# Reworked TensorE waits that guard reuse of PSUM banks in the last slots of the layer-1 encoder pipeline (`output`, `turn_norm2`, `up`, `down`)

A Trainium2 kernel in raw Bass, reviewed for correctness before it was run.

## The reference

~~~python
import numpy as np
import jax
import jax.numpy as jnp
def _softmax(x, axis=-1):
    return jax.nn.softmax(x, axis=axis)
def _gelu(x):
    return jax.nn.gelu(x, approximate=True)
def _silu(x):
    return jax.nn.silu(x)
def _sigmoid(x):
    return jax.nn.sigmoid(x)
def _layernorm(x, axis=-1, eps=1e-05):
    m = jnp.mean(x, axis=axis, keepdims=True)
    v = jnp.var(x, axis=axis, keepdims=True)
    return (x - m) / jnp.sqrt(v + eps)
def _scatter_add(tgt, idx, src, axis=0):
    return tgt.at[idx].add(src)
def _segment_sum(src, seg, n):
    return jax.ops.segment_sum(src, seg, n)
kernel_name = 'mk_seq_postln_d2_jaxref_r8_ee975c'
def setup_inputs(seed: int=0):
    np.random.seed(seed)
    _w = jnp.asarray
    def _L0_attn_setup():
        import jax, jax.numpy as jnp
        import numpy as np
        B, T, D = (2, 256, 128)
        H = 16
        DH = D // H
        EPS = 1e-06
        def _feature_map(x):
            return jax.nn.elu(x) + 1.0
        key = jax.random.key(seed)
        ks = jax.random.split(key, 9)
        s = 0.02
        return {'x': jax.random.normal(ks[0], (B, T, D), dtype=jnp.float32), 'Wq': jax.random.normal(ks[1], (D, D), dtype=jnp.float32) * s, 'bq': jnp.zeros((D,), dtype=jnp.float32), 'Wk': jax.random.normal(ks[2], (D, D), dtype=jnp.float32) * s, 'bk': jnp.zeros((D,), dtype=jnp.float32), 'Wv': jax.random.normal(ks[3], (D, D), dtype=jnp.float32) * s, 'bv': jnp.zeros((D,), dtype=jnp.float32), 'Wo': jax.random.normal(ks[4], (D, D), dtype=jnp.float32) * s, 'bo': jnp.zeros((D,), dtype=jnp.float32)}
    _L0_attn_in = _L0_attn_setup()
    def _L0_ffn_setup():
        import jax, jax.numpy as jnp
        import numpy as np
        TOPK = 8
        NUM_EXPERTS = 64
        FFN = 384
        CAPACITY = 160
        def _swiglu(x, w1, w2):
            h = x @ w1.T
            x1, x2 = jnp.split(h, 2, axis=-1)
            return x1 * jax.nn.silu(x2) @ w2.T
        key = jax.random.key(seed)
        ks = jax.random.split(key, 6)
        B, S, H = (1, 64, 128)
        scale = 0.02
        return {'hidden_states': jax.random.normal(ks[0], (B, S, H), jnp.float32), 'wg': jax.random.normal(ks[1], (NUM_EXPERTS, H), jnp.float32) * scale, 'shared_w1': jax.random.normal(ks[2], (2 * FFN, H), jnp.float32) * scale, 'shared_w2': jax.random.normal(ks[3], (H, FFN), jnp.float32) * scale, 'expert_w1': jax.random.normal(ks[4], (NUM_EXPERTS, 2 * FFN, H), jnp.float32) * scale, 'expert_w2': jax.random.normal(ks[5], (NUM_EXPERTS, H, FFN), jnp.float32) * scale}
    _L0_ffn_in = _L0_ffn_setup()
    def _L1_attn_setup():
        import math
        import jax, jax.numpy as jnp
        import numpy as np
        B, T, D, H, L = (8, 256, 128, 16, 4)
        DK = D // H
        EPS_LN = 1e-05
        EPS_ATTN = 1e-06
        def _layernorm(x, scale, bias):
            mu = jnp.mean(x, axis=-1, keepdims=True)
            var = jnp.mean(jnp.square(x - mu), axis=-1, keepdims=True)
            return (x - mu) * jax.lax.rsqrt(var + EPS_LN) * scale + bias
        def _sinusoidal_pos_emb(t, d):
            half = d // 2
            freq = jnp.exp(jnp.arange(half, dtype=jnp.float32) * (-math.log(10000.0) / (half - 1)))
            pos = (jnp.arange(t, dtype=jnp.float32) + 1.0)[:, None] * freq[None, :]
            return jnp.concatenate([jnp.sin(pos), jnp.cos(pos)], axis=-1)
        def _linear_attention(q, k, v):
            qp = jax.nn.elu(q) + 1.0
            kp = jax.nn.elu(k) + 1.0
            kv = jnp.einsum('bshd,bshm->bhmd', kp, v)
            ksum = jnp.sum(kp, axis=1)
            z = 1.0 / (jnp.einsum('blhd,bhd->blh', qp, ksum) + EPS_ATTN)
            return jnp.einsum('blhd,bhmd,blh->blhm', qp, kv, z)
        def _encoder_layer(x, Wq, bq, Wk, bk, Wv, bv, Wo, bo, W1, b1, W2, b2, ln1_s, ln1_b, ln2_s, ln2_b):
            b, t, d = x.shape
            h = _layernorm(x, ln1_s, ln1_b)
            q = (h @ Wq + bq).reshape(b, t, H, DK)
            k = (h @ Wk + bk).reshape(b, t, H, DK)
            v = (h @ Wv + bv).reshape(b, t, H, DK)
            attn = _linear_attention(q, k, v).reshape(b, t, d)
            x = x + (attn @ Wo + bo)
            h = _layernorm(x, ln2_s, ln2_b)
            h = jax.nn.relu(h @ W1 + b1) @ W2 + b2
            return x + h
        key = jax.random.key(seed)
        ks = jax.random.split(key, 8)
        w = lambda k, shape: jax.random.normal(k, shape, dtype=jnp.float32) * 0.02
        return {'x_in': jax.random.normal(ks[0], (B, T, D), dtype=jnp.float32), 'Wq': w(ks[1], (L, D, D)), 'bq': jnp.zeros((L, D), jnp.float32), 'Wk': w(ks[2], (L, D, D)), 'bk': jnp.zeros((L, D), jnp.float32), 'Wv': w(ks[3], (L, D, D)), 'bv': jnp.zeros((L, D), jnp.float32), 'Wo': w(ks[4], (L, D, D)), 'bo': jnp.zeros((L, D), jnp.float32), 'W1': w(ks[5], (L, D, 4 * D)), 'b1': jnp.zeros((L, 4 * D), jnp.float32), 'W2': w(ks[6], (L, 4 * D, D)), 'b2': jnp.zeros((L, D), jnp.float32), 'ln1_s': jnp.ones((L, D), jnp.float32), 'ln1_b': jnp.zeros((L, D), jnp.float32), 'ln2_s': jnp.ones((L, D), jnp.float32), 'ln2_b': jnp.zeros((L, D), jnp.float32), 'lnf_s': jnp.ones((D,), jnp.float32), 'lnf_b': jnp.zeros((D,), jnp.float32)}
    _L1_attn_in = _L1_attn_setup()
    def _L1_ffn_setup():
        import jax, jax.numpy as jnp
        import numpy as np
        CAPACITY_RATIO = 0.75
        key = jax.random.key(seed)
        k1, k2, k3 = jax.random.split(key, 3)
        B, L, D = (4, 1024, 128)
        x = jax.random.normal(k1, (B, L, D), dtype=jnp.float32)
        w_router = jax.random.normal(k2, (D,), dtype=jnp.float32) * 0.02
        w_block = jax.random.normal(k3, (D, D), dtype=jnp.float32) * 0.02
        return {'x': x, 'w_router': w_router, 'w_block': w_block}
    _L1_ffn_in = _L1_ffn_setup()
    _d = {'L0_attn_x': _L0_attn_in['x'], 'L0_attn_Wq': _L0_attn_in['Wq'], 'L0_attn_bq': _L0_attn_in['bq'], 'L0_attn_Wk': _L0_attn_in['Wk'], 'L0_attn_bk': _L0_attn_in['bk'], 'L0_attn_Wv': _L0_attn_in['Wv'], 'L0_attn_bv': _L0_attn_in['bv'], 'L0_attn_Wo': _L0_attn_in['Wo'], 'L0_attn_bo': _L0_attn_in['bo'], 'L0_ffn_wg': _L0_ffn_in['wg'], 'L0_ffn_shared_w1': _L0_ffn_in['shared_w1'], 'L0_ffn_shared_w2': _L0_ffn_in['shared_w2'], 'L0_ffn_expert_w1': _L0_ffn_in['expert_w1'], 'L0_ffn_expert_w2': _L0_ffn_in['expert_w2'], 'L1_attn_Wq': _L1_attn_in['Wq'], 'L1_attn_bq': _L1_attn_in['bq'], 'L1_attn_Wk': _L1_attn_in['Wk'], 'L1_attn_bk': _L1_attn_in['bk'], 'L1_attn_Wv': _L1_attn_in['Wv'], 'L1_attn_bv': _L1_attn_in['bv'], 'L1_attn_Wo': _L1_attn_in['Wo'], 'L1_attn_bo': _L1_attn_in['bo'], 'L1_attn_W1': _L1_attn_in['W1'], 'L1_attn_b1': _L1_attn_in['b1'], 'L1_attn_W2': _L1_attn_in['W2'], 'L1_attn_b2': _L1_attn_in['b2'], 'L1_attn_ln1_s': _L1_attn_in['ln1_s'], 'L1_attn_ln1_b': _L1_attn_in['ln1_b'], 'L1_attn_ln2_s': _L1_attn_in['ln2_s'], 'L1_attn_ln2_b': _L1_attn_in['ln2_b'], 'L1_attn_lnf_s': _L1_attn_in['lnf_s'], 'L1_attn_lnf_b': _L1_attn_in['lnf_b'], 'L1_ffn_w_router': _L1_ffn_in['w_router'], 'L1_ffn_w_block': _L1_ffn_in['w_block']}
    _x0 = _d['L0_attn_x']
    _d['L0_attn_x'] = jax.random.normal(jax.random.fold_in(jax.random.key(seed), 1), (8, 256, 128), dtype=_x0.dtype)
    del _x0
    return _d
def reference(L0_attn_x, L0_attn_Wq, L0_attn_bq, L0_attn_Wk, L0_attn_bk, L0_attn_Wv, L0_attn_bv, L0_attn_Wo, L0_attn_bo, L0_ffn_wg, L0_ffn_shared_w1, L0_ffn_shared_w2, L0_ffn_expert_w1, L0_ffn_expert_w2, L1_attn_Wq, L1_attn_bq, L1_attn_Wk, L1_attn_bk, L1_attn_Wv, L1_attn_bv, L1_attn_Wo, L1_attn_bo, L1_attn_W1, L1_attn_b1, L1_attn_W2, L1_attn_b2, L1_attn_ln1_s, L1_attn_ln1_b, L1_attn_ln2_s, L1_attn_ln2_b, L1_attn_lnf_s, L1_attn_lnf_b, L1_ffn_w_router, L1_ffn_w_block):
    def _L0_attn_ref(x, Wq, bq, Wk, bk, Wv, bv, Wo, bo):
        import jax, jax.numpy as jnp
        import numpy as np
        B, T, D = (2, 256, 128)
        H = 16
        DH = D // H
        EPS = 1e-06
        def _feature_map(x):
            return jax.nn.elu(x) + 1.0
        b, t, d = x.shape
        q = (x @ Wq.T + bq).reshape(b, t, H, DH).transpose(0, 2, 1, 3)
        k = (x @ Wk.T + bk).reshape(b, t, H, DH).transpose(0, 2, 1, 3)
        v = (x @ Wv.T + bv).reshape(b, t, H, DH).transpose(0, 2, 1, 3)
        q = _feature_map(q)
        k = _feature_map(k)
        kv = jnp.einsum('bhtd,bhte->bhtde', k, v)
        kv_cum = jnp.cumsum(kv, axis=2)
        numerator = jnp.einsum('bhtd,bhtde->bhte', q, kv_cum)
        k_cum = jnp.cumsum(k, axis=2)
        denominator = jnp.einsum('bhtd,bhtd->bht', q, k_cum)
        denominator = jnp.maximum(denominator, EPS)[..., None]
        out = numerator / denominator
        out = out.transpose(0, 2, 1, 3).reshape(b, t, d)
        return out @ Wo.T + bo
    def _L0_ffn_ref(hidden_states, wg, shared_w1, shared_w2, expert_w1, expert_w2):
        import jax, jax.numpy as jnp
        import numpy as np
        TOPK = 8
        NUM_EXPERTS = 64
        FFN = 384
        CAPACITY = 160
        def _swiglu(x, w1, w2):
            h = x @ w1.T
            x1, x2 = jnp.split(h, 2, axis=-1)
            return x1 * jax.nn.silu(x2) @ w2.T
        B, S, H = hidden_states.shape
        T = B * S
        x = hidden_states.reshape(T, H)
        shared_out = _swiglu(x, shared_w1, shared_w2)
        logits = x.astype(jnp.float32) @ wg.T
        gates = jax.nn.softmax(logits, axis=-1)
        w_topk, idx_topk = jax.lax.top_k(gates, TOPK)
        denom = jnp.maximum(w_topk.sum(-1, keepdims=True), jnp.finfo(jnp.float32).eps)
        w_topk = w_topk / denom
        A = T * TOPK
        flat_e = idx_topk.reshape(A)
        flat_w = w_topk.reshape(A)
        flat_t = jnp.repeat(jnp.arange(T), TOPK)
        order = jnp.argsort(flat_e)
        se, st, sw = (flat_e[order], flat_t[order], flat_w[order])
        counts = jnp.zeros(NUM_EXPERTS, jnp.int32).at[flat_e].add(1)
        starts = jnp.cumsum(counts) - counts
        rank = jnp.arange(A) - starts[se]
        valid = rank < CAPACITY
        buf = jnp.zeros((NUM_EXPERTS, CAPACITY, H), x.dtype).at[se, rank].set(x[st], mode='drop')
        h = jnp.einsum('ech,efh->ecf', buf, expert_w1)
        x1, x2 = jnp.split(h, 2, axis=-1)
        out = jnp.einsum('ecf,ehf->ech', x1 * jax.nn.silu(x2), expert_w2)
        y = out[se, jnp.clip(rank, 0, CAPACITY - 1)]
        y = jnp.where(valid[:, None], y * sw[:, None].astype(y.dtype), 0.0)
        combined = jnp.zeros((T, H), x.dtype).at[st].add(y)
        return (shared_out + combined).reshape(B, S, H)
    def _L1_attn_ref(x_in, Wq, bq, Wk, bk, Wv, bv, Wo, bo, W1, b1, W2, b2, ln1_s, ln1_b, ln2_s, ln2_b, lnf_s, lnf_b):
        import math
        import jax, jax.numpy as jnp
        import numpy as np
        B, T, D, H, L = (8, 256, 128, 16, 4)
        DK = D // H
        EPS_LN = 1e-05
        EPS_ATTN = 1e-06
        def _layernorm(x, scale, bias):
            mu = jnp.mean(x, axis=-1, keepdims=True)
            var = jnp.mean(jnp.square(x - mu), axis=-1, keepdims=True)
            return (x - mu) * jax.lax.rsqrt(var + EPS_LN) * scale + bias
        def _sinusoidal_pos_emb(t, d):
            half = d // 2
            freq = jnp.exp(jnp.arange(half, dtype=jnp.float32) * (-math.log(10000.0) / (half - 1)))
            pos = (jnp.arange(t, dtype=jnp.float32) + 1.0)[:, None] * freq[None, :]
            return jnp.concatenate([jnp.sin(pos), jnp.cos(pos)], axis=-1)
        def _linear_attention(q, k, v):
            qp = jax.nn.elu(q) + 1.0
            kp = jax.nn.elu(k) + 1.0
            kv = jnp.einsum('bshd,bshm->bhmd', kp, v)
            ksum = jnp.sum(kp, axis=1)
            z = 1.0 / (jnp.einsum('blhd,bhd->blh', qp, ksum) + EPS_ATTN)
            return jnp.einsum('blhd,bhmd,blh->blhm', qp, kv, z)
        def _encoder_layer(x, Wq, bq, Wk, bk, Wv, bv, Wo, bo, W1, b1, W2, b2, ln1_s, ln1_b, ln2_s, ln2_b):
            b, t, d = x.shape
            h = _layernorm(x, ln1_s, ln1_b)
            q = (h @ Wq + bq).reshape(b, t, H, DK)
            k = (h @ Wk + bk).reshape(b, t, H, DK)
            v = (h @ Wv + bv).reshape(b, t, H, DK)
            attn = _linear_attention(q, k, v).reshape(b, t, d)
            x = x + (attn @ Wo + bo)
            h = _layernorm(x, ln2_s, ln2_b)
            h = jax.nn.relu(h @ W1 + b1) @ W2 + b2
            return x + h
        b, t, d = x_in.shape
        x = math.sqrt(d) * x_in + _sinusoidal_pos_emb(t, d)[None, :, :]
        for i in range(L):
            x = _encoder_layer(x, Wq[i], bq[i], Wk[i], bk[i], Wv[i], bv[i], Wo[i], bo[i], W1[i], b1[i], W2[i], b2[i], ln1_s[i], ln1_b[i], ln2_s[i], ln2_b[i])
        return _layernorm(x, lnf_s, lnf_b)
    def _L1_ffn_ref(x, w_router, w_block):
        import jax, jax.numpy as jnp
        import numpy as np
        CAPACITY_RATIO = 0.75
        B, L, D = x.shape
        k = max(1, int(L * CAPACITY_RATIO))
        scores = jnp.einsum('bld,d->bl', x, w_router)
        _, top_idx = jax.lax.top_k(scores, k)
        selected = jnp.take_along_axis(x, top_idx[:, :, None], axis=1)
        processed = jax.nn.gelu(jnp.einsum('bkd,de->bke', selected, w_block))
        batch_idx = jnp.arange(B)[:, None]
        out = x.at[batch_idx, top_idx].set(processed)
        return out
    x = L0_attn_x
    x = _layernorm(x + _L0_attn_ref(x, L0_attn_Wq, L0_attn_bq, L0_attn_Wk, L0_attn_bk, L0_attn_Wv, L0_attn_bv, L0_attn_Wo, L0_attn_bo), axis=-1)
    x = _layernorm(x + _L0_ffn_ref(x, L0_ffn_wg, L0_ffn_shared_w1, L0_ffn_shared_w2, L0_ffn_expert_w1, L0_ffn_expert_w2), axis=-1)
    x = _layernorm(x + _L1_attn_ref(x, L1_attn_Wq, L1_attn_bq, L1_attn_Wk, L1_attn_bk, L1_attn_Wv, L1_attn_bv, L1_attn_Wo, L1_attn_bo, L1_attn_W1, L1_attn_b1, L1_attn_W2, L1_attn_b2, L1_attn_ln1_s, L1_attn_ln1_b, L1_attn_ln2_s, L1_attn_ln2_b, L1_attn_lnf_s, L1_attn_lnf_b), axis=-1)
    x = _layernorm(x + _L1_ffn_ref(x, L1_ffn_w_router, L1_ffn_w_block), axis=-1)
    return x
_drawn_inputs = setup_inputs
def setup_inputs(seed=0):
    import zlib
    import numpy as np
    out = dict(_drawn_inputs(seed))
    spreads = {'L0_attn_bq': (0.0, 0.8),
     'L0_attn_bk': (0.0, 0.8),
     'L0_attn_bv': (0.0, 0.393),
     'L0_attn_bo': (0.0, 0.1),
     'L1_attn_bq': (0.0, 2.0),
     'L1_attn_bk': (0.0, 2.0),
     'L1_attn_bv': (0.0, 0.8),
     'L1_attn_bo': (0.0, 0.8),
     'L1_attn_b1': (0.0, 0.8),
     'L1_attn_b2': (0.0, 0.8),
     'L1_attn_ln1_s': (1.0, 0.6),
     'L1_attn_ln1_b': (0.0, 0.8),
     'L1_attn_ln2_s': (1.0, 0.6),
     'L1_attn_ln2_b': (0.0, 0.8),
     'L1_attn_lnf_s': (1.0, 0.2),
     'L1_attn_lnf_b': (0.0, 0.1)}
    factors = {'L0_attn_Wq': 8.0,
     'L0_attn_Wk': 8.0,
     'L0_attn_Wv': 6.142,
     'L0_ffn_wg': 8.0,
     'L0_ffn_shared_w1': 5.2,
     'L0_ffn_shared_w2': 5.007,
     'L0_ffn_expert_w1': 8.0,
     'L0_ffn_expert_w2': 8.0,
     'L1_attn_Wq': 22.897,
     'L1_attn_Wk': 8.0,
     'L1_attn_Wv': 8.0,
     'L1_attn_Wo': 8.0,
     'L1_attn_W1': 8.0,
     'L1_attn_W2': 7.76}
    for name, (base, spread) in spreads.items():
        noise = np.random.default_rng([zlib.crc32(name.encode()), seed]).standard_normal(out[name].shape)
        drawn = base * np.exp(spread * noise) if base else spread * noise
        out[name] = jnp.asarray(drawn.astype(out[name].dtype))
    for name, factor in factors.items():
        out[name] = (out[name] * factor).astype(out[name].dtype)
    return out
~~~

## The kernel before

This version failed with a data race:

~~~text
PsumBankConflict: PSUM bank conflict (core 0): PE WRITE(bank5) and the earlier DVE READ(bank5) both use PSUM bank 5, partitions 0-31, and nothing orders them: the earlier instruction is DVE instruction #1175 and engine PE is only synchronized with DVE instructions through #1174. Two engines may not access one 2048-byte PSUM bank within the same 32-partition quadrant at the same time, reads included and whether or not their bytes overlap (here partitions 0-127 on DVE and 0-127 on PE): the bank is one single-ported RAM per partition and the hardware does not arbitrate. On trn2 the NEFF runs to completion and NRT reports TRAINIUM_NC_ERROR_TYPE_PSUM_COLLISION (NRT_EXEC_COMPLETED_WITH_ERR, code 1004), a colliding read can return corrupted data and a colliding Activation or DVE write is mostly dropped; measured for every pairing of a PE write, an Activation read or write and a DVE read or write in one block, clean across quadrants and across banks. Order the two with a semaphore wait, or put them on different banks. (neuron-cc's scheduler fences such pairs, in a pass concourse does not run; Tile serializes the accesses to each PSUM bank.)
Prior Instruction I-5202 : DVE TensorTensor wait:S[plus_b2]>=15 out=[dt.float32@shared_set+1024:[[2048, 128], [1, 512]]] in=[dt.float32@bank5_set:[[512, 128], [1, 512]], dt.float32@x1t_set+1024:[[2048, 128], [1, 512]]] op=AluOpType.add  update:S[x_ready]++1
[cut]
~~~

Parts that the change does not touch are left out, as marked.

~~~python
from contextlib import ExitStack
import numpy as np
import concourse.bass as bass
from concourse import mybir
ALU = mybir.AluOpType
ACT = mybir.ActivationFunctionType
AX = mybir.AxisListType
F32 = mybir.dt.float32
F16 = mybir.dt.float16
I32 = mybir.dt.int32
U32 = mybir.dt.uint32
P = 128
D = 128
BATCH, SEQ = 8, 256
TOK = BATCH * SEQ
TILES = TOK // P
GT = 4
GROUP = GT * P
GROUPS = TOK // GROUP
HEADS, DH = 16, 8
NE, TOPK, CAP, FFN = 64, 8, 160, 384
FB = FFN // P
EG = 8
NEG = NE // EG
RA, RB = 16, 10
LAYERS, FF = 4, 512
FFB = FF // P
KEEP = int(SEQ * 0.75)
ARENA = 22528
EPS_LN, EPS_ATTN = 1e-5, 1e-6
ROUTED = D + NE
SKIP = 65536
C_ID, C_BLK, C_HEAD, C_SEL, C_TRI, C_ONES, C_PE, C_EXP, C_TOK, C_RESET = 0, 128, 256, 272, 528, 656, 784, 1040, 1048, 1064
C_BEFORE = C_RESET + GROUP
C_ALL = C_BEFORE + 2 * SEQ
# ... lines 36 to 74 left out
def program(nc, cst, xt0, xr0, l0w, l0p, bo0, l0s, ew, l1w, l1p, l1r, fin_r, mod_w, out):
    with ExitStack() as ctx:
        def sb(name, shape, dt=F32):
            return ctx.enter_context(nc.sbuf_tensor(name, [P] + shape, dt))
        sems = {}
        def sem(name):
            if name not in sems:
                sems[name] = ctx.enter_context(nc.semaphore(name))
            return sems[name]
        bank = [ctx.enter_context(nc.psum_tensor(f"bank{i}", [P, 512], F32)) for i in range(8)]
        dispatch_dram = nc.dram_tensor("dispatch_rows", [TOK, ROUTED], F32).ap()
        returned_dram = nc.dram_tensor("returned_rows", [TOK * TOPK, D], F32).ap()
        C = sb("consts", [C_ALL])
# ... lines 88 to 96 left out
        def carve(parts, at=0):
            made = {}
            for name, shape, dt in parts:
                n = int(np.prod(shape))
                words = n if dt != F16 else n // 2
                a = arena[:, at:at + words]
                if dt != F32:
# ... lines 104 to 112 left out
        A = carve([("xt", (TOK,), F32), ("w", (2 * P + DH * P + P,), F32),
# ... lines 114 to 117 left out
        T = carve([("an", (GROUPS, GROUP), F32), ("ant", (GROUPS, GROUP), F32), ("xs", (GROUPS, GROUP), F32)],
# ... lines 119 to 127 left out
        NORMS = {"first": (0, 0), "combine": (0, GROUPS), "final": (0, 2 * GROUPS),
# ... lines 129 to 148 left out
        TE = TILES * NE
        R = carve([("a", (TILES, NEG * RA * EG), F16), ("b", (2 * RB, TE), F16), ("mask", (TE,), F16), ("mask_ei", (TE,), F16),
                   ("upto_ei", (TE,), F16), ("place", (TE,), F16), ("token", (TE,), F16), ("ai", (TE,), F16),
                   ("bi", (TE,), F16), ("here", (TE,), F16)])
        Z = 2 * D + 1
        LW, LP = 12 * P, 9
        at_relu = ARENA - (2 * FFB * GROUP + 2 * TOPK * D)
        B = carve([("h", (GROUPS, GT, D), F32), ("ht", (GROUPS, GROUP), F32), ("q", (GROUPS, GROUP), F32),
                   ("z", (GROUPS, GT * Z), F32), ("kp", (GROUPS, GT, D), F32), ("eq", (2, GROUP), F32),
                   ("ek", (2, GT, D), F32), ("kvm", (GROUPS, 2 * (D + HEADS)), F32)])
        B.update(carve([("relu", (2, FFB, GROUP), F32)], at_relu))
        layer_cols = sb("layer_cols", [LAYERS, LP])
        bq_up = sb("bq_up", [LAYERS])
        den1, rden1 = sb("den1", [2, GT, HEADS]), sb("rden1", [2, GT, HEADS])
        E = carve([("got", (2, RB, ROUTED), F32), ("xt", (2, EG, RB * RA), F32), ("yt", (2, RB, P), F32),
# ... lines 164 to 218 left out
        ITEMS = GROUPS * LAYERS
# ... lines 220 to 243 left out
        W_Q, W_K, W_V, W_O = 0, P, 2 * P, (2 + DH) * P
# ... lines 245 to 250 left out
        def _(sp):
# ... lines 252 to 289 left out
            with sp.Fori(1, LAYERS) as l:
# ... lines 291 to 294 left out
                sp.dma_start(w_o, w[:, 3 * P:4 * P]).then_inc(sem("o_in"), 16)
                sp.wait_ge(sem("up_mm"), FFB * GROUPS * l)
                sp.dma_start(w_up, w[:, 4 * P:8 * P]).then_inc(sem("up_in"), 16)
                sp.wait_ge(sem("down_mm"), GROUPS * l)
# ... lines 299 to 304 left out
        def _(pe):
            def project_qk(i):
                if not isinstance(i, int) or i:
                    pe.wait_ge(sem("k_ready"), i)
                pe.matmul(bank[0][:], w0[:, W_Q:W_Q + P], cols(xt, i), start=True, stop=True)
                pe.matmul(bank[1][:], w0[:, W_K:W_K + P], cols(xt, i), start=True, stop=True).then_inc(
                    sem("qk_mm"), 1)
            def project_v(i):
                for e in range(DH):
                    pe.wait_ge(sem("kv_ready"), i * DH + (e - 1 if e > 1 else 0))
                    pe.matmul(bank[2 + e % 2][:], w0[:, W_V + P * e:W_V + P * e + P], cols(xt, i),
                              start=True, stop=True).then_inc(sem("v_mm"), 1)
# ... lines 317 to 379 left out
                                       x1t[:, GROUP * h + P * t:GROUP * h + P * t + P], sw[:, 0:NE],
                                       start=True, stop=True)
                    mm.then_inc(sem("logits_mm"), 1)
            wg, sw1, sw2 = sw[:, 0:NE], sw[:, NE:NE + 2 * FFN], sw[:, NE + 2 * FFN:].rearrange("p (f d) -> p f d", d=D)
            def shared_expert(g):
                for f in range(FB):
                    pe.wait_ge(sem("hidden_read"), g * FB + (1 if f == FB - 1 else 0))
                    pe.matmul(bank[2 + 2 * f][:], sw1[:, P * (FB + f):P * (FB + f) + P], cols(x1t, g),
                              start=True, stop=True)
                    pe.matmul(bank[3 + 2 * f][:], sw1[:, P * f:P * f + P], cols(x1t, g),
                              start=True, stop=True).then_inc(sem("hidden_mm"), 1)
                pe.wait_ge(sem("hidden_ready"), (g + 1) * FB)
                pe.wait_ge(sem("shared_ready"), g)
                for t in range(GT):
                    for f in range(FB):
                        mm = pe.matmul(bank[0][:, P * t:P * t + P], hidden[:, 2 * FB + f, P * t:P * t + P], sw2[:, f, :],
                                       start=(f == 0), stop=(f == FB - 1))
                mm.then_inc(sem("shared_mm"), 1)
            pe.wait_ge(sem("logits_ready"), GROUPS)
            pe.wait_ge(sem("x1t_ready"), GROUPS)
            with pe.Fori(0, 2) as g:
                shared_expert(g)
            pe.wait_ge(sem("masks_ready"), 1)
            pe.wait_ge(sem("shared_ready"), 2)
            for h in range(2):
                pe.matmul(bank[h][:], ones16[:], R["upto_ei"].rearrange("p (e i) -> p i e", i=TILES)[:, 8 * h:8 * h + 8, :],
                          start=True, stop=False)
                mm = pe.matmul(bank[h][:], tri16[:], R["mask"][:, 512 * h:512 * h + 512], start=False, stop=True)
            mm.then_inc(sem("rank_mm"), 1)
            pe.wait_ge(sem("rank_read"), 1)
            with pe.Fori(2, GROUPS) as g:
                shared_expert(g)
            a16 = R["a"].rearrange("p i (g n) -> p i g n", n=RA * EG)
            b16 = R["b"].rearrange("p b (i e) -> p b i e", e=NE)
            pe.wait_ge(sem("hidden_read"), GROUPS * FB)
            pe.wait_ge(sem("one_hots_ready"), 1)
            with pe.Fori(0, NEG // 2) as it:
                for u in range(2):
                    pe.wait_ge(sem("slots_read"), 2 * it)
                    for i in range(TILES):
                        lhs = a16[:, i, bass.ds(2 * it + u, 1), :].rearrange("p g n -> p (g n)")
                        mm = pe.matmul(bank[2 + u][:, 0:2 * RB * EG], lhs, b16[:, :, i, bass.ds(EG * (2 * it + u), EG)],
                                       start=(i == 0), stop=(i == TILES - 1))
                    mm.then_inc(sem("slots_mm"), 1)
            def turn_inputs(G, u, m):
                pe.wait_ge(sem(f"gathered{u}"), 16 * RB * (m + 1))
                for c in range(3):
                    if c < 2:
                        if not isinstance(G, int) or G:
                            pe.wait_ge(sem("turned_y_read"), 3 * (G - 1))
                    else:
                        pe.wait_ge(sem("xt_ready"), 3 * G + 1)
                    for b in range(4 * c, min(4 * c + 4, RB)):
                        mm = pe.transpose(bank[7 - c % 2][:, P * (b % 4):P * (b % 4) + P], E["got"][:, u, b, 0:D], ident)
                    mm.then_inc(sem("turned_x"), 1)
            def turn_results(G, u, more):
                for c in range(3):
                    if c < 2:
                        if more:
                            pe.wait_ge(sem("xt_ready"), 3 * G + 5 + c)
                        else:
                            pe.wait_ge(sem("turned_y_read"), 3 * G)
                    else:
                        pe.wait_ge(sem("turned_y_read"), 3 * G + 1)
                    for b in range(4 * c, min(4 * c + 4, RB)):
                        mm = pe.transpose(bank[6 + c % 2][:, P * (b % 4):P * (b % 4) + P], E["yt"][:, u, b, :], ident)
                    mm.then_inc(sem("turned_y"), 1)
            def expert_hidden(G, u, j):
                n = G * EG + j
                pe.wait_ge(sem(f"expert_in{j}"), 16 * (G + 1))
                pe.wait_ge(sem("prod_g_ready"), n - 1 if j > 1 else G * EG)
                for part in (1, 0):
                    for f in range(FB):
                        mm = pe.matmul(bank[2 * (j % 2) + part][:, CAP * f:CAP * f + CAP],
                                       ring[:, j, P * (FB * part + f):P * (FB * part + f) + P], E["xt"][:, u, j, :],
                                       start=True, stop=True)
                    mm.then_inc(sem("gate_mm" if part else "value_mm"), 1)
            def expert_result(G, u, j):
                n = G * EG + j
                pe.wait_ge(sem("prod_g_ready"), n + 1)
                pe.wait_ge(sem("yt_ready"), n - 1 if j > 1 else G * EG)
                for f in range(FB):
                    mm = pe.matmul(bank[4 + j % 2][:, 0:CAP], ring[:, j, P * (2 * FB + f):P * (2 * FB + f) + P],
                                   E["prod"][:, j % 2, CAP * f:CAP * f + CAP], start=(f == 0), stop=(f == FB - 1))
                mm.then_inc(sem("y_mm"), 1)
            def expert_group(G, u, m, more):
                pe.wait_ge(sem("xt_ready"), 3 * (G + 1))
                for j in range(EG):
                    expert_hidden(G, u, j)
                    if j:
                        expert_result(G, u, j - 1)
                if more:
                    turn_inputs(G + 1, 1 - u, m + u)
                expert_result(G, u, EG - 1)
                pe.wait_ge(sem("yt_ready"), (G + 1) * EG)
                turn_results(G, u, more)
            turn_inputs(0, 0, 0)
            pe.wait_ge(sem("shared_ready"), GROUPS)
            pe.wait_ge(sem("slots_read"), NEG)
            with pe.Fori(0, NEG // 2 - 1) as m:
                for u in range(2):
                    expert_group(2 * m + u, u, m, True)
            expert_group(NEG - 2, 0, NEG // 2 - 1, True)
            expert_group(NEG - 1, 1, NEG // 2 - 1, False)
            def turn(src, b, done):
                for t in range(GT):
                    mm = pe.transpose(bank[b][:, P * t:P * t + P], src[:, t, :], ident)
                mm.then_inc(sem(done), 1)
            def turn_norm1(n, k, g):
                pe.wait_ge(sem("h1_ready"), n + 1)
                if k >= 3:
                    pe.wait_ge(sem("h2t_ready"), n - 2)
                turn(B["h"][:, g], 0, "turned1")
            def project(n, k, g, l):
                pe.wait_ge(sem("qkv_in"), 16 * (l + 1))
                pe.wait_ge(sem("ht_ready"), n + 1)
                if k >= 2:
                    pe.wait_ge(sem("mid_ready"), n - 1)
                pe.matmul(bank[2][:], w_qkv[:, 0:P], B["ht"][:, g], start=True, stop=True).then_inc(sem("q1_mm"), 1)
                if k >= 3:
                    pe.wait_ge(sem("relu_ready"), FFB * (n - 2))
                for h in range(2):
                    for t in range(2):
                        mm = pe.matmul(bank[3 + h][:, 2 * D * t:2 * D * t + 2 * D],
                                       B["ht"][:, g, P * (2 * h + t):P * (2 * h + t) + P], w_qkv[:, P:3 * P],
                                       start=True, stop=True)
                    mm.then_inc(sem("kv1_mm"), 1)
            def sum_kv(n, k, g):
                pe.wait_ge(sem("kp_ready"), n + 1)
                pe.wait_ge(sem("x_ready"), n + 2 if k < ITEMS - 1 else ITEMS + 1)
                for t in range(GT):
                    mm = pe.matmul(bank[5][:, (D + 1) * (t // 2):(D + 1) * (t // 2 + 1)], B["kp"][:, g, t, :],
                                   zrow(g)[:, t, D:Z], start=(t % 2 == 0), stop=(t % 2 == 1))
                mm.then_inc(sem("kvsum_mm"), 1)
            def attend(n, k, g):
                pe.wait_ge(sem("kvm_ready"), n + 1)
                if k >= 2:
                    pe.wait_ge(sem("relu_ready"), FFB * (n - 1))
                for t in range(GT):
                    mm = pe.matmul(bank[6 + t // 2][:, (D + HEADS) * (t % 2):(D + HEADS) * (t % 2 + 1)],
                                   B["q"][:, g, P * t:P * t + P], kvm(g)[:, t // 2, :], start=True, stop=True)
                mm.then_inc(sem("num_mm"), 1)
            def turn_attention(n, k, g):
                pe.wait_ge(sem("an1_ready"), n + 1)
                if k >= 1:
                    pe.wait_ge(sem("at_ready"), n)
                turn(B["h"][:, g], 1, "turned2")
            def output(n, k, g, l):
                pe.wait_ge(sem("o_in"), 16 * (l + 1))
                pe.wait_ge(sem("at_ready"), n + 1)
                pe.wait_ge(sem("q1_ready"), n + 2 if k < ITEMS - 1 else ITEMS)
                for t in range(GT):
                    mm = pe.matmul(bank[2][:, P * t:P * t + P], B["ht"][:, g, P * t:P * t + P], w_o,
                                   start=True, stop=True)
                mm.then_inc(sem("out1_mm"), 1)
            def turn_norm2(n, k, g):
                pe.wait_ge(sem("h2_ready"), n + 1)
                pe.wait_ge(sem("ht_ready"), n + 3 if k < ITEMS - 2 else ITEMS)
                if k == ITEMS - 1:
                    pe.wait_ge(sem("gelu_ready"), 1)
                turn(B["h"][:, g], 0, "turned3")
            def up(n, k, g, l):
                pe.wait_ge(sem("up_in"), 16 * (l + 1))
                pe.wait_ge(sem("h2t_ready"), n + 1)
                for f in range(FFB):
                    if f == 0:
                        pe.wait_ge(sem("z_ready"), 2 * (n + 3) if k < ITEMS - 2 else 2 * ITEMS)
                    if f == 2:
                        pe.wait_ge(sem("an1_ready"), n + 2 if k < ITEMS - 1 else ITEMS)
                    pe.matmul(bank[(3, 4, 6, 7)[f]][:], w_up[:, P * f:P * f + P], B["ht"][:, g], start=True,
                              stop=True).then_inc(sem("up_mm"), 1)
            def down(n, k, g, l):
                pe.wait_ge(sem("down_in"), 16 * (l + 1))
                pe.wait_ge(sem("relu_ready"), FFB * (n + 1))
                pe.wait_ge(sem("kvm_ready"), n + 3 if k < ITEMS - 2 else ITEMS)
                for t in range(GT):
                    for f in range(FFB):
                        mm = pe.matmul(bank[5][:, P * t:P * t + P],
                                       B["relu"][:, g % 2, f, P * t:P * t + P], w_down[:, P * f:P * f + P],
                                       start=(f == 0), stop=(f == FFB - 1))
                mm.then_inc(sem("down_mm"), 1)
            def score(g):
                pe.wait_ge(sem("mod_in"), 16)
                pe.wait_ge(sem("x3_ready"), g + 1)
                if g:
                    pe.wait_ge(sem("x3t_ready"), g)
                else:
                    pe.wait_ge(sem("at_ready"), ITEMS)
                turn(state[:, GT * g:GT * g + GT], 1, "turned_x3")
                pe.wait_ge(sem("x3t_ready"), g + 1)
                if g:
                    pe.wait_ge(sem("scores_ready"), g)
                else:
                    pe.wait_ge(sem("mid_ready"), ITEMS)
                pe.matmul(bank[2][:], mod_sb[:, 0:P], B["ht"][:, g], start=True, stop=True).then_inc(
                    sem("score_mm"), 1)
                if g:
                    pe.wait_ge(sem("gelu_ready"), g)
                if g < 2:
                    pe.wait_ge(sem("h2t_ready"), ITEMS - 1 + g)
                for t in range(GT):
                    mm = pe.matmul(bank[0][:, P * t:P * t + P], B["ht"][:, g, P * t:P * t + P], mod_sb[:, P:2 * P],
                                   start=True, stop=True)
                mm.then_inc(sem("block_mm"), 1)
            def slot(t, k, l):
                g = k % GROUPS
                if item(k, 1):
                    sum_kv(t - 1, k - 1, (g - 1) % GROUPS)
                if item(k, 0):
                    turn_norm1(t, k, g)
                if item(k, 1):
                    attend(t - 1, k - 1, (g - 1) % GROUPS)
                if item(k, 0):
                    project(t, k, g, layer_of(l, k, 0))
                if item(k, 1):
                    turn_attention(t - 1, k - 1, (g - 1) % GROUPS)
                if item(k, 2):
                    turn_norm2(t - 2, k - 2, (g - 2) % GROUPS)
                if item(k, 3):
                    down(t - 3, k - 3, (g - 3) % GROUPS, layer_of(l, k, 3))
                if item(k, 1):
                    output(t - 1, k - 1, (g - 1) % GROUPS, layer_of(l, k, 1))
                if item(k, 2):
                    up(t - 2, k - 2, (g - 2) % GROUPS, layer_of(l, k, 2))
                if ITEMS <= k < ITEMS + GROUPS:
                    score(k - ITEMS)
            pipeline(pe, slot)
        @block.scalar
        def _(act):
            def exps(i):
                if not isinstance(i, int) or i:
                    act.wait_ge(sem("k_ready"), i)
                act.wait_ge(sem("qk_mm"), i + 1)
                act.activation(eqk[:, 0, :], bank[0][:], ACT.Exp, bias=l0ps[:, 0:1])
                act.activation(eqk[:, 1, :], bank[1][:], ACT.Exp, bias=l0ps[:, 1:2]).then_inc(sem("exp_ready"), 1)
            def keep_att(i):
                act.wait_ge(sem("att_mm"), i + 1)
                act.activation(att[:, bass.ds(i, 1), :].rearrange("p a n -> p (a n)"), bank[4][:],
                               ACT.Copy).then_inc(sem("att_ready"), 1)
            act.wait_ge(sem("l0p_in"), 16)
            exps(0)
            with act.Fori(0, GROUPS - 1) as i:
                exps(i + 1)
                keep_att(i)
            keep_att(GROUPS - 1)
            for g in range(GROUPS):
                act.wait_ge(sem("turned_an"), g + 1)
                act.activation(T["ant"][:, g, :], bank[3 + g % 2][:], ACT.Copy).then_inc(sem("ant_ready"), 1)
            for g in range(GROUPS + 1):
                if g < GROUPS:
                    act.wait_ge(sem("turned_x1"), g + 1)
                    act.activation(cols(x1t, g), bank[5 + g % 2][:], ACT.Copy).then_inc(sem("x1t_ready"), 1)
                if g:
                    act.wait_ge(sem("logits_mm"), g)
                    act.activation(tiles(logits, g - 1), bank3(3 + (g - 1) % 2, NE), ACT.Copy).then_inc(
                        sem("logits_ready"), 1)
            act.wait_ge(sem("shifted_ready"), 1)
            act.activation(gates[:], gates[:], ACT.Exp).then_inc(sem("gates_exp"), 1)
            def shared_halves(g):
                for f in range(FB):
                    act.wait_ge(sem("hidden_mm"), g * FB + f + 1)
                    act.wait_ge(sem("hidden_ready"), g * FB)
                    act.activation(hidden[:, FB + f, :], bank[2 + 2 * f][:], ACT.Silu)
                    act.activation(hidden[:, f, :], bank[3 + 2 * f][:], ACT.Copy).then_inc(sem("hidden_read"), 1)
            def keep_shared(g):
                act.wait_ge(sem("shared_mm"), g + 1)
                act.activation(tiles_at(shared, g), bank3(0), ACT.Copy).then_inc(sem("shared_ready"), 1)
            with act.Fori(0, 2) as g:
                shared_halves(g)
                keep_shared(g)
            act.wait_ge(sem("b_index"), 1)
            act.activation(R["bi"], logits_i, ACT.Copy).then_inc(sem("bi_ready"), 1)
            with act.Fori(2, GROUPS) as g:
                shared_halves(g)
                keep_shared(g)
            def silu_of(G, u, j):
                n = G * EG + j
                act.wait_ge(sem("gate_mm"), n + 1)
                act.wait_ge(sem("prod_g_ready"), n - 1 if j > 1 else G * EG)
                act.activation(E["silu"][:, j % 2, :], bank[2 * (j % 2) + 1][:, 0:FB * CAP], ACT.Silu).then_inc(
                    sem("silu_ready"), 1)
            def keep_result(G, u, j):
                act.wait_ge(sem("y_mm"), G * EG + j + 1)
                if j == 0 and not (isinstance(G, int) and G < 2):
                    act.wait_ge(sem("turned_y"), 3 * (G - 1))
                act.activation(E["yt"][:, u].rearrange("p b (a e) -> p b a e", e=EG)[:, :, :, j],
                               bank[4 + j % 2][:, 0:CAP].rearrange("p (b a) -> p b a", a=RA), ACT.Copy).then_inc(
                    sem("yt_ready"), 1)
            def expert_group(G, u):
                for j in range(EG):
                    silu_of(G, u, j)
                    if j:
                        keep_result(G, u, j - 1)
                keep_result(G, u, EG - 1)
            expert_group(0, 0)
            expert_group(1, 1)
            with act.Fori(1, NEG // 2) as m:
                for u in range(2):
                    expert_group(2 * m + u, u)
            def norm1_columns(n, g, l):
                act.wait_ge(sem("turned1"), n + 1)
                act.sem_inc(sem("act_steps"))
                act.activation(B["ht"][:, g], bank[0][:], ACT.Identity, bias=layer_col(l, 2),
                               scale=layer_col(l, 1)).then_inc(sem("ht_ready"), 1)
            def exp_q(n, k, g, l):
                act.wait_ge(sem("q1_mm"), n + 1)
                if k >= 2:
                    act.wait_ge(sem("q1_ready"), n - 1)
                act.sem_inc(sem("act_steps"))
                act.activation(B["eq"][:, g % 2], bank[2][:], ACT.Exp, bias=layer_col(l, 0)).then_inc(
                    sem("eq_ready"), 1)
            def exp_k(n, k, g):
                act.wait_ge(sem("z_ready"), 2 * (n + 1))
                if k >= 2:
                    act.wait_ge(sem("kp_ready"), n - 1)
                act.activation(B["ek"][:, g % 2], zrow(g)[:, :, 0:D], ACT.Exp, bias=minus_one[:]).then_inc(
                    sem("ek_ready"), 1)
            def attention_columns(n, g):
                act.wait_ge(sem("turned2"), n + 1)
                act.activation(B["ht"][:, g], bank[1][:], ACT.Copy).then_inc(sem("at_ready"), 1)
            def norm2_columns(n, g, l):
                act.wait_ge(sem("turned3"), n + 1)
                act.sem_inc(sem("act_steps"))
                act.activation(B["ht"][:, g], bank[0][:], ACT.Identity, bias=layer_col(l, 4),
                               scale=layer_col(l, 3)).then_inc(sem("h2t_ready"), 1)
            def relus(n, k, g, l):
                if k >= 2:
                    act.wait_ge(sem("down_mm"), n - 1)
                for f in range(FFB):
                    act.wait_ge(sem("up_mm"), FFB * n + f + 1)
                    act.sem_inc(sem("act_steps"))
                    act.activation(B["relu"][:, g % 2, f], bank[(3, 4, 6, 7)[f]][:], ACT.Relu,
                                   bias=layer_col(l, 5 + f)).then_inc(sem("relu_ready"), 1)
            def gelus(g):
                act.wait_ge(sem("turned_x3"), g + 1)
# ... lines 715 to 741 left out
        def _(pool):
# ... lines 743 to 782 left out
            def gather(G, u):
                if not (isinstance(G, int) and G < 2):
                    pool.wait_ge(sem("slot_gate_ready"), G - 1)
                pool.wait_ge(sem("indices_ready"), 1)
# ... lines 787 to 795 left out
            def scatter(G, u, m):
                if not isinstance(m, int) or m:
                    pool.wait_ge(sem(f"scattered{u}"), 16 * RB * m)
                pool.tensor_copy(scatter_ix[:, u:u + 1, :], scatter_all[:, bass.ds(G, 1), :]).then_inc(
# ... lines 800 to 823 left out
            def slot(t, k, l):
# ... lines 825 to 827 left out
                if item(k, -1):
                    norm_rstd(pool, "norm1", t + 1, g + 1)
                    pool.wait_ge(sem("x_ready"), t + 2)
                    pool.sem_inc(sem("pool_steps"))
                    pool.tensor_tensor(tiles(plus, (g + 1) % GROUPS), tiles(state, (g + 1) % GROUPS),
                                       row_of(layer_of(l, k, -1), 2), ALU.add).then_inc(sem("plus_bo"), 1)
                if 0 <= k - (ITEMS - 1) < GROUPS:
                    f = k - (ITEMS - 1)
                    norm_rstd(pool, "final", f, f)
                    pool.wait_ge(sem("x_ready"), ITEMS + f + 1)
                    pool.tensor_tensor(tiles(plus, f), tiles(x2, f),
                                       fin_rows[:, D:2 * D].unsqueeze(1).to_broadcast([P, GT, D]), ALU.add).then_inc(
                        sem("plus_lnf"), 1)
                if item(k, 1):
                    norm_rstd(pool, "norm2", t - 1, g - 1)
                    pool.wait_ge(sem("mid_ready"), t)
                    pool.sem_inc(sem("pool_steps"))
                    pool.tensor_tensor(tiles(plus, (g - 1) % GROUPS), tiles(state, (g - 1) % GROUPS),
# ... lines 846 to 854 left out
        def _(v):
# ... lines 856 to 862 left out
            with v.Fori(0, GROUPS) as i:
# ... lines 864 to 877 left out
                def kv_of(e):
                    v.wait_ge(sem("v_mm"), i * DH + e + 1)
                    v.wait_ge(sem("run_ready"), i * DH + (e - 1 if e > 1 else 0))
                    v.scalar_tensor_tensor(kv[:, e % 2, :], bank[2 + e % 2][:], l0ps[:, 2 + e:3 + e], k0,
                                           ALU.add, ALU.mult).then_inc(sem("kv_ready"), 1)
                kv_of(0)
                for e in range(DH):
                    if e + 1 < DH:
                        kv_of(e + 1)
                    v.wait_ge(sem("kv_ready"), i * DH + e + 1)
                    v.wait_ge(sem("prod_ready"), i * DH + (e - 1 if e > 1 else 0))
                    v.tensor_tensor_scan(run[:, e % 2, :], reset, kv[:, e % 2, :], 0.0, ALU.mult,
                                         ALU.add).then_inc(sem("run_ready"), 1)
# ... lines 891 to 1002 left out
            def product(G, u, j):
                n = G * EG + j
                v.wait_ge(sem("silu_ready"), n + 1)
                v.wait_ge(sem("value_mm"), n + 1)
                v.wait_ge(sem("y_mm"), n - 1 if j > 1 else G * EG)
                v.tensor_tensor(E["prod"][:, j % 2, :], bank[2 * (j % 2)][:, 0:FB * CAP], E["silu"][:, j % 2, :],
                                ALU.mult).then_inc(sem("prod_g_ready"), 1)
            def rows_back(G, u, m):
                if not isinstance(m, int) or m:
                    v.wait_ge(sem(f"scattered{u}"), 16 * RB * m)
                v.wait_ge(sem("slot_gate_ready"), G + 1)
# ... lines 1014 to 1032 left out
            H = B["h"]
# ... lines 1034 to 1045 left out
            def begin_state(g):
                norm_apply(v, "combine", g, g, H[:, g], tiles(x2, g), "x2_ready")
                v.wait_ge(sem("x2_ready"), g + 1)
                for h in range(2):
                    ins = v.scalar_tensor_tensor(state[:, GT * g + 2 * h:GT * g + 2 * h + 2, :],
                                                 x2[:, GT * g + 2 * h:GT * g + 2 * h + 2, :], root_d, pe_rows,
                                                 ALU.mult, ALU.add)
                ins.then_inc(sem("x_ready"), 1)
            def features(n, g, l):
                for h in range(2):
                    v.wait_ge(sem("kv1_mm"), 2 * n + h + 1)
                    v.tensor_tensor(zrow(g)[:, 2 * h:2 * h + 2, 0:2 * D],
                                    bank[3 + h][:].rearrange("p (i n) -> p i n", i=2),
                                    lrows[:, bass.ds(l, 1), 0:2 * D].to_broadcast([P, 2, 2 * D]), ALU.add).then_inc(
                        sem("z_ready"), 1)
                v.wait_ge(sem("eq_ready"), n + 1)
                ch.after(ch.did(v.tensor_scalar(B["eq"][:, g % 2], B["eq"][:, g % 2], 1.0, None, ALU.min)))
                v.scalar_tensor_tensor(B["q"][:, g], bank[2][:], bq_up[:, bass.ds(l, 1)], B["eq"][:, g % 2], ALU.add,
                                       ALU.max).then_inc(sem("q1_ready"), 1)
            def features_k(n, g):
                v.wait_ge(sem("ek_ready"), n + 1)
                v.scalar_tensor_tensor(B["kp"][:, g], B["ek"][:, g % 2], 1.0, zrow(g)[:, :, 0:D], ALU.min,
                                       ALU.max).then_inc(sem("kp_ready"), 1)
            def mask_kv(n, g):
# ... lines 1070 to 1072 left out
                v.tensor_tensor(kvm(g)[:, :, D:D + HEADS], head.unsqueeze(1).to_broadcast([P, 2, HEADS]),
                                kvs[:, :, D:D + 1].to_broadcast([P, 2, HEADS]), ALU.mult).then_inc(
                    sem("kvm_ready"), 1)
            def divide(n, g):
                s = g % 2
# ... lines 1078 to 1084 left out
                for h in range(2):
                    ins = v.tensor_tensor(
                        H[:, g, 2 * h:2 * h + 2, :].rearrange("p i (h d) -> p i h d", d=DH),
                        parts[h][:, :, 0:D].rearrange("p i (h d) -> p i h d", d=DH),
                        rden1[:, s, 2 * h:2 * h + 2, :].unsqueeze(3).to_broadcast([P, 2, HEADS, DH]), ALU.mult)
                ins.then_inc(sem("an1_ready"), 1)
            def residual1(n, g):
                v.wait_ge(sem("out1_mm"), n + 1)
                v.wait_ge(sem("plus_bo"), n + 1)
                v.tensor_tensor(tiles(state, g), bank3(2), tiles(plus, g), ALU.add).then_inc(sem("mid_ready"), 1)
                v.wait_ge(sem("mid_ready"), n + 1)
                norm_stats(v, ch, "norm2", n, g, tiles(state, g))
            def residual2(n, g):
                v.wait_ge(sem("down_mm"), n + 1)
                v.wait_ge(sem("plus_b2"), n + 1)
                v.tensor_tensor(tiles(state, g), bank3(5), tiles(plus, g), ALU.add).then_inc(sem("x_ready"), 1)
            def apply_final(g):
                norm_apply(v, "final", g, g, tiles(state, g), H[:, g], "hf_ready")
# ... lines 1103 to 1112 left out
            def choose(g):
# ... lines 1114 to 1120 left out
                for t in range(GT):
                    i = GT * g + t
                    seq = scores[:, g % 2, SEQ * (t // 2):SEQ * (t // 2 + 1)]
                    v.tensor_scalar(junk[:, 0:SEQ] if t % 2 else junk[:, SEQ:2 * SEQ], seq, own_s[:, i:i + 1], None,
                                    ALU.is_gt, ALU.add, accum_out=higher[:, i:i + 1])
                    ch.after(ch.did(v.scalar_tensor_tensor(
                        junk[:, 2 * SEQ:3 * SEQ] if t % 2 else junk[:, 3 * SEQ:4 * SEQ], seq, own_s[:, i:i + 1],
                        before[:, t % 2, :], ALU.is_equal, ALU.mult, accum_out=equal[:, i:i + 1])))
                ch.after(ch.did(v.tensor_tensor(place_s[:, gs], higher[:, gs], equal[:, gs], ALU.add)))
# ... lines 1130 to 1142 left out
            def slot(t, k, l):
# ... lines 1144 to 1163 left out
                if item(k, -1):
                    g1 = (g + 1) % GROUPS
                    v.wait_ge(sem("x_ready"), t + 2)
                    norm_stats(v, ch, "norm1", t + 1, g1, tiles(state, g1))
                if 0 <= k - (ITEMS - 1) < GROUPS:
                    f = k - (ITEMS - 1)
                    v.wait_ge(sem("x_ready"), ITEMS + f + 1)
                    norm_stats(v, ch, "final", f, f, tiles(state, f))
                if item(k, 1):
# ... lines 1173 to 1192 left out
            def body(l):
                if l is None:
                    ch.end_loop(LAYERS - 1)
                else:
                    ch.loop(l - 1, steps)
            pipeline(v, slot, body)
def pack(inputs):
# ... lines 1200 to 1209 left out
    w2 = a["L0_ffn_expert_w2"].transpose(0, 2, 1).reshape(NE, FB, P, D).transpose(0, 2, 1, 3).reshape(NE, P, FB * D)
    lw2 = a["L1_attn_W2"].reshape(LAYERS, FFB, P, D).transpose(0, 2, 1, 3).reshape(LAYERS, P, FFB * D)
    b1 = a["L1_attn_b1"].reshape(LAYERS, FFB, P).transpose(0, 2, 1)
    cols = [a["L1_attn_" + n][:, :, None] for n in ("bq", "ln1_s", "ln1_b", "ln2_s", "ln2_b")]
    return {
# ... lines 1215 to 1229 left out
def kernel(**inputs):
# ... lines 1231 to 1234 left out
    aps = [nc.dram_tensor(k, v.shape, mybir.dt.from_np(v.dtype), kind="ExternalInput").ap() for k, v in arrays.items()]
    out = nc.dram_tensor("out", (P, TILES, D), F32, kind="ExternalOutput").ap()
# ... lines 1237 to 1241 left out
~~~

## The change

In the last slots, the pipeline has no newer item whose evacuation can stand in for "this bank is free", so the clamped waits (`else ITEMS`, `else 2 * ITEMS`) no longer name the bank's last reader. In place of each clamped wait, the change puts a wait on the instruction that last read the bank: the previous item's residual, norm columns or relus, or the `gelu_ready` wait that was already there. Steady-state waits keep their values. The aim is to remove the bank 5 conflict between `down` and `residual2`, and any like it in the drain slots.

~~~diff
--- before.py
+++ after.py
@@ -526,33 +526,44 @@
                 turn(B["h"][:, g], 1, "turned2")
             def output(n, k, g, l):
                 pe.wait_ge(sem("o_in"), 16 * (l + 1))
                 pe.wait_ge(sem("at_ready"), n + 1)
-                pe.wait_ge(sem("q1_ready"), n + 2 if k < ITEMS - 1 else ITEMS)
+                if k < ITEMS - 1:
+                    pe.wait_ge(sem("q1_ready"), n + 2)
+                else:
+                    pe.wait_ge(sem("mid_ready"), n)
                 for t in range(GT):
                     mm = pe.matmul(bank[2][:, P * t:P * t + P], B["ht"][:, g, P * t:P * t + P], w_o,
                                    start=True, stop=True)
                 mm.then_inc(sem("out1_mm"), 1)
             def turn_norm2(n, k, g):
                 pe.wait_ge(sem("h2_ready"), n + 1)
-                pe.wait_ge(sem("ht_ready"), n + 3 if k < ITEMS - 2 else ITEMS)
-                if k == ITEMS - 1:
+                if k < ITEMS - 2:
+                    pe.wait_ge(sem("ht_ready"), n + 3)
+                elif k < ITEMS - 1:
+                    pe.wait_ge(sem("h2t_ready"), n)
+                else:
                     pe.wait_ge(sem("gelu_ready"), 1)
                 turn(B["h"][:, g], 0, "turned3")
             def up(n, k, g, l):
                 pe.wait_ge(sem("up_in"), 16 * (l + 1))
                 pe.wait_ge(sem("h2t_ready"), n + 1)
                 for f in range(FFB):
-                    if f == 0:
-                        pe.wait_ge(sem("z_ready"), 2 * (n + 3) if k < ITEMS - 2 else 2 * ITEMS)
-                    if f == 2:
-                        pe.wait_ge(sem("an1_ready"), n + 2 if k < ITEMS - 1 else ITEMS)
+                    if k >= ITEMS - 2 and (f < 2 or k == ITEMS - 1):
+                        pe.wait_ge(sem("relu_ready"), FFB * (n - 1) + f + 1)
+                    elif f == 0:
+                        pe.wait_ge(sem("z_ready"), 2 * (n + 3))
+                    elif f == 2:
+                        pe.wait_ge(sem("an1_ready"), n + 2)
                     pe.matmul(bank[(3, 4, 6, 7)[f]][:], w_up[:, P * f:P * f + P], B["ht"][:, g], start=True,
                               stop=True).then_inc(sem("up_mm"), 1)
             def down(n, k, g, l):
                 pe.wait_ge(sem("down_in"), 16 * (l + 1))
                 pe.wait_ge(sem("relu_ready"), FFB * (n + 1))
-                pe.wait_ge(sem("kvm_ready"), n + 3 if k < ITEMS - 2 else ITEMS)
+                if k < ITEMS - 2:
+                    pe.wait_ge(sem("kvm_ready"), n + 3)
+                else:
+                    pe.wait_ge(sem("x_ready"), GROUPS + n)
                 for t in range(GT):
                     for f in range(FFB):
                         mm = pe.matmul(bank[5][:, P * t:P * t + P],
                                        B["relu"][:, g % 2, f, P * t:P * t + P], w_down[:, P * f:P * f + P],
~~~

## The check

The check is the build for the chip, then a run in the instruction-level simulator with its race detector on. The run must end, and the outputs must be finite and agree with the reference within bounds. The ways it can end:

A. it passes
B. a data race: two accesses to the same memory (SBUF, PSUM or DRAM) that nothing orders, a PSUM bank conflict among them
C. a semaphore race: a wait that different increments can meet, or an increment or clear that is not ordered with a wait and can change what the wait sees
D. deadlock or hang: instructions wait on each other for ever, whether the build finds the cycle, the simulator stops, or the run times out
E. NaN or inf turns up in an output or on the way
F. wrong values: finite, but they differ from the reference by more than the check allows
G. a read of memory that was never written or still holds another tile's data, or an access out of bounds
H. the build refuses the kernel: no space, an operand or instruction that the hardware rules do not allow, or a check of the builder such as low-precision accumulation
I. the chip stops the program with an error

## The review, before the run

`ITEMS` is 16 and `GROUPS` is 4. PE order in slot t is sum_kv(t-1), turn_norm1(t), attend(t-1), project(t), turn_attention(t-1), turn_norm2(t-2), down(t-3), output(t-1), up(t-2), score(t-16). For each bank, the question is who used it last before the write.

**Bank 5, the reported conflict.** `x_ready` gets 4 increments from `begin_state` and one per `residual2`, so residual2(n-1) brings it to 4+n.
- down(13) follows sum_kv(15) in slot 16 and waits `kvm_ready` 16. Correct.
- down(14) in slot 17 follows down(13), since sum_kv(16) does not exist. It now waits `x_ready` 18, which is residual2(13).
- down(15) waits `x_ready` 19, which is residual2(14), the DVE instruction named in the error.
- sum_kv(15) waits 17, which is residual2(12). Correct.

**Bank 2.**
- output(14) waits `q1_ready` 16, after project(15).
- output(15) follows output(14), because there is no project(16). It waits `mid_ready` 15, which is residual1(14).
- score(0) waits `mid_ready` 16, and later groups wait `scores_ready`.

**Bank 0.**
- turn_norm2(13) waits `ht_ready` 16.
- turn_norm2(14) follows turn_norm2(13) and waits `h2t_ready` 14, which is norm2_columns(13).
- turn_norm2(15) follows the block matmuls of score(0) and waits `gelu_ready` 1.
- score(0) and score(1) wait `h2t_ready` 15 and 16. Scores 1 to 3 also wait `gelu_ready` g.

**Banks 3 and 4.**
- up(13) waits `z_ready` 32.
- up(14) follows up(13) and waits `relu_ready` 4*13+f+1, which is 53 and 54.
- up(15) waits 57 and 58.

**Banks 6 and 7.**
- up(14) follows attend(15) in the same slot. For k=14 and f=2 the first condition is false, so the code falls to `an1_ready` n+2 = 16. Correct, and f=3 is covered by the same wait.
- up(15) follows up(14) and waits 59 and 60.

**Bank 1.** turn_attention waits `at_ready` n. score(0) waits `at_ready` 16, then `x3t_ready` g. This is unchanged and correct.

**Removed waits.** Each was already met earlier in PE program order:
- `ht_ready` 16 by project(15);
- `q1_ready` 16 by output(14);
- `z_ready` 32 by up(13);
- `kvm_ready` 16 by down(13);
- `an1_ready` 16 by turn_attention(15).

No ordering is lost.

**Deadlock.**
- residual2(14) had run before the conflicting PE write in the failing run, so it does not need down(15) or anything behind it.
- residual2(13) was evidently ordered before down(14) already, because no conflict was reported there.
- The relu waits in `up` are implied by the `down` earlier in the same slot, which waits `FFB * (n + 1)`.
- `residual1(14)`, which brings `mid_ready` to 15, itself waits only out1_mm 15, from slot 15, and `plus_bo`.
- turn_norm2(15) kept its `gelu_ready` wait, which the earlier run passed.

**Semaphores.** The visible increments of `x_ready` and `mid_ready` are all on DVE, and those of `h2t_ready` and `relu_ready` on ACT. The counts only grow, and no new increment is added.

**SBUF reuse.**
- `B["ht"][:, g]` is rewritten only after a later PE transpose has completed, which covers the earlier PE reads.
- `B["relu"]` is double-buffered, and `relus` waits `down_mm` n-1.
- `H[:, g]` is rewritten by `apply_final` after residual2(12+g), which waits for a `down` later than turn_norm2(12+g).
- The Pool's final write to `plus` waits `x_ready` 17+f, exactly residual2(12+f).

**Build, shapes and numerics.** No operand, tile or arithmetic changes. Steady-state expressions keep the same values. The new branches need k of at least 14, which should fall only in the statically written drain slots.

**Least trust.** This is the code after the old failure point: down(15), residual2(15), score(2), score(3), and the choose and output stage. The earlier run stopped before them, and much of `gelus` and `choose` is not shown. What is visible repeats per group with matching counts. A further unordered access there, or a numeric fault not yet reached, is the remaining risk.

Chances: A 0.74, B 0.12, C 0.02, D 0.03, E 0.01, F 0.05, G 0.01, H 0.01, I 0.01.

Forecast: A

## The result

The version passed the check.

## Why

The earlier run fixes the point that matters. Its conflict names a DVE add that waits `S[plus_b2]>=15`. `residual2` waits `plus_b2` at `n + 1`, so this is n = 14. The output offset `shared_set+1024` agrees, since group 14 % 4 = 2 starts at element 2 * 512. The next write to bank 5 is then `down` for item 15. The old wait there was `kvm_ready` at `ITEMS`, 16, which names the reader of `sum_kv` for item 15. That value had already been met by `attend` and by `down` for item 13. It said nothing of `residual2` for item 14, which had read the bank since.

The new wait is `pe.wait_ge(sem("x_ready"), GROUPS + n)`. `begin_state` supplies four increments and each `residual2` one more, so `residual2` for item n-1 brings the count to 4 + n. Item 15 waits for 19, exactly the read named in the error. Item 14 waits for 18. Two slips nearby would break it, neither of them run:
- Leaving out `GROUPS` gives 15, reached by `residual2` for item 10, four items too early, and the conflict returns.
- `GROUPS + n + 1` asks for 20. `down` would stand ahead of `residual2` for its own item and wait for it, while that `residual2` waits `down_mm` at `n + 1`. That is a deadlock.

The other replaced waits point at the right readers.
- **Bank 2.** `output` for item 15 follows `output` for item 14 and waits `mid_ready` 15, that is `residual1` for item 14.
- **Bank 0.** `turn_norm2` for item 14 waits `h2t_ready` 14. `up` for item 13, one slot earlier, had already waited for that value, so this wait adds no order.
- **Banks 3 and 4.** `up` for items 14 and 15 waits `FFB * (n - 1) + f + 1`: 53 and 54, then 57 and 58. `down` earlier in the same slot already waits `FFB * (n + 1)` for its own item, which is 56 and then 60, so these waits add none either.
- **Banks 6 and 7.** Item 14 keeps `an1_ready` 16, because `attend` for item 15 used those banks in between. The test `(f < 2 or k == ITEMS - 1)` keeps that branch. With `k >= ITEMS - 2` alone, the wait would be `relu_ready` 55 and 56, already met, and nothing in `up` would name the read in `divide` for item 15 (not run). The order would still hold, since `turn_attention` for item 15, earlier in the same slot, already waits `an1_ready` 16.

No cycle arises. In the failing run `residual2` for item 14 came before the PE write without any help from `down` for item 15. All the new waits name the previous item, never the current one.

The edit in `output` was not needed besides the one in `down`: in the earlier run PE had passed `output` for item 15 before it came to `down` for item 15, and no bank 2 conflict was reported there. `turn_norm2` for item 14 waits `h2_ready` 15 earlier in the same slot, and the producer of `h2_ready` is left out. The earlier run reports one conflict only, and no run with some of the edits left out is shown. Why `down` for item 14 raised no conflict before depends on the DVE slot order, which is left out.

## On a chip

The Trainium skill's page "PSUM — Partial Sum Buffer" says the hardware does not arbitrate bank collisions, so on a chip these banks rest wholly on the semaphore order that the simulator's detector accepted. The "ScalarE: Activation LUTs" page gives table functions such as Exp a measurable error. No chip run is shown.

## The review in hindsight

The forecast was right. The deciding step was counting `x_ready` from its first increments: "`x_ready` gets 4 increments from `begin_state` and one per `residual2`, so residual2(n-1) brings it to 4+n". That showed the new wait in `down` names the DVE read in the error, neither one too early nor one too late. The second strong step used the failing run against a deadlock: `residual2` for item 14 had run before the conflicting write, so it could not depend on that write.

The review also took the branch in `up` at k = 14 and f = 2 and saw that it falls through to `an1_ready` 16.

It could have gone one step further on redundancy. It noted that the relu waits were implied by `down`, but not that `h2t_ready` 14 in `turn_norm2` had already been waited for by `up` for item 13. That would have shown the new waits on banks 0, 3 and 4 add no order, leaving fewer places to doubt. This is a matter of economy and changed nothing in the verdict.

## What to carry to other kernels

In a software pipeline, a wait that frees a bank often names the reader belonging to a newer item. When the pipeline drains, that item no longer exists, and clamping the count to the final total can leave a wait that is already met and orders nothing. For each drain slot, find the last access to the bank by each other engine and count its semaphore from the first increment, prologue included. Then check that the wait, or one passed earlier, covers that access, whichever item it belongs to, and does not name one that itself waits for the write being guarded, which would be a deadlock.
